# A change to a kernel

A Trainium2 kernel in raw Bass. Each change is traced through the code before it is run; then its result is given, and at the end why.

## The inputs

From the reference program:

~~~python
kernel_name = 'mk_lm_tower_d2_tok_ids512_r4_52a926'
~~~

The reference program's inputs, by name, type and shape:

~~~text
x: int32 [16, 512]
L0_tok_W: float32 [128, 50257]
L0_attn_gru_wih: float32 [4, 384, 128]
L0_attn_gru_whh: float32 [4, 384, 128]
L0_attn_gru_bih: float32 [4, 384]
L0_attn_gru_bhh: float32 [4, 384]
L0_attn_wq: float32 [4, 128, 128]
L0_attn_wk: float32 [4, 128, 128]
L0_attn_wv: float32 [4, 128, 128]
L0_attn_w_beat: float32 [4, 128, 256]
L0_attn_norm_g: float32 [4, 128]
L0_attn_norm_b: float32 [4, 128]
L0_attn_w_mix: float32 [128, 512]
L0_attn_bn_g: float32 [128]
L0_attn_bn_b: float32 [128]
L0_ffn_Wq: float32 [1024, 128]
L0_ffn_bq: float32 [1024]
L0_ffn_keys: float32 [8, 2, 128, 64]
L0_ffn_w_down_embed: float32 [16384, 128]
L0_ffn_w_up_embed: float32 [16384, 128]
L1_attn_gamma: float32 [128]
L1_attn_w_qkv: float32 [128, 1536]
L1_attn_w_out: float32 [512, 128]
L1_ffn_pos_w: float32 [128, 1, 3]
L1_ffn_pos_b: float32 [128]
L1_ffn_qkv_w: float32 [384, 128]
L1_ffn_qkv_b: float32 [384]
L1_ffn_wo_w: float32 [128, 128]
L1_ffn_wo_b: float32 [128]
~~~

## The kernel

This version passes the check below. Parts that the changes do not touch are left out, as marked.

~~~python
from contextlib import ExitStack
import numpy as np
import concourse.bass as bass
from concourse import mybir
ALU = mybir.AluOpType
ACT = mybir.ActivationFunctionType
AX = mybir.AxisListType.X
F32 = mybir.dt.float32
I32 = mybir.dt.int32
U32 = mybir.dt.uint32
P = 128
B, T, D = 16, 512, 128
# ... lines 13 to 19 left out
NEG = -1e30
LN_EPS = 1e-5
H = 8
# ... lines 23 to 25 left out
SLOTS = H * TOP
GROUPS = 4
GS = SLOTS // GROUPS
GELU_A = 0.7978845608028654
GELU_B = GELU_A * 0.044715
# ... lines 31 to 36 stand in the diff
    values = [v if isinstance(v, int) else eng.to_reg(v) for _, v in waits]
    eng.wait_ge(*met)
    for (sem, _), value in zip(waits, values):
        eng.wait_ge(sem, value)
class Steps:
    def __init__(self, eng, sem):
        self.eng, self.sem, self.n = eng, sem, 0
    def restart(self):
        self.eng.sem_clear(self.sem)
        self.n = 0
    def then(self, ins):
        ins.then_inc(self.sem, 1)
        self.n += 1
        self.eng.wait_ge(self.sem, self.n)
    def mark(self, ins):
        ins.then_inc(self.sem, 1)
        self.n += 1
    def wait(self):
        self.wait_lag(0)
    def wait_lag(self, lag):
        if self.n > lag:
            self.eng.wait_ge(self.sem, self.n - lag)
# ... lines 59 to 65 left out
    for _ in range(3):
# ... lines 67 to 73 left out
def layer0(nc, d, hidden):
    with ExitStack() as ctx:
        def sb(name, shape, dt=F32):
            return ctx.enter_context(nc.sbuf_tensor(name, shape, dt))
        def pair(name, shape, dt=F32):
            return [sb(f"{name}_of{j}", shape, dt) for j in range(2)]
        def sem(name):
            return ctx.enter_context(nc.semaphore(name))
# ... lines 82 to 98 left out
        ident = sb("ident", [P, P])
# ... lines 100 to 109 left out
        q_t = sb("q_t", [P, K, P])
        k_t = sb("k_t", [P, K, 2, P])
# ... lines 112 to 132 left out
        h1 = pair("h1", [P, P])
        stats = sb("stats", [P, K + 1, 6])
        mv = sb("mv", [P, K + 1, 2])
        rstd = sb("rstd", [P, K + 1])
        shift = sb("shift", [P, K])
# ... lines 138 to 157 left out
        rows = sb("rows", [P, SLOTS, 2 * P])
# ... lines 159 to 165 left out
        def bank(name):
            return ctx.enter_context(nc.psum_tensor(name, [P, 512], F32))
        nr_bank, z_bank = bank("nr_bank"), bank("z_bank")
        S = [bank(f"S{i}") for i in range(6)]
# ... lines 170 to 173 left out
        weights_in = sem("weights_in")
# ... lines 175 to 237 left out
        LOADS = 16 * (len(consts) + len(spread))
        XG = GATES * K
        block = ctx.enter_context(nc.Block())
        def rounds(eng, round_):
            round_(0, 0, mixing=False, experts=False)
            round_(1, 1, experts=False)
            with eng.Fori(1, TILES // 2 - 1) as i:
                round_(2 * i, 0)
                round_(2 * i + 1, 1)
            round_(TILES - 2, 0)
            round_(TILES - 1, 1, inputs=False)
            round_(TILES, 0, gru=False, inputs=False)
            round_(TILES + 1, 1, gru=False, inputs=False, mixing=False)
# ... lines 251 to 597 left out
        def _(dve):
# ... lines 599 to 626 left out
            def gru_step(n, s, par, dots=None):
# ... lines 628 to 640 left out
                V.scalar_tensor_tensor(np2[:, :, :], np1[:, :, :], 0.5, x_of[:, 2, :, :], ALU.mult, ALU.add).then_inc(n_pre, 1)
# ... lines 642 to 644 left out
                V.tensor_tensor(z_in[:, :, :], by_thread(z_bank[:, 0:KB]), x_of[:, 1, :, :], ALU.add).then_inc(z_pre, 1)
# ... lines 646 to 649 left out
                own.wait()
# ... lines 651 to 654 left out
            def norm_threads(n, par, inputs):
# ... lines 656 to 663 left out
                own.wait()
# ... lines 665 to 667 left out
                own.wait()
                rsqrt(nc, own, rstd[:, 0:w], mv[:, 0:w, 1], nt, w, LN_EPS)
                V.scalar_tensor_tensor(shift[:, :], mv[:, 0:K, 0], -1.0, rstd[:, 0:K], ALU.mult, ALU.mult).then_inc(thr_stats, 1)
# ... lines 671 to 685 left out
            def key_tops(n, g):
# ... lines 687 to 691 left out
                own.wait()
# ... lines 693 to 695 left out
                V.max_index(top_i[:, h, c, :], top_s[:, h, c, :], src).then_inc(key_top, 1)
            def best_pairs(n):
# ... lines 698 to 702 left out
                own.wait()
# ... lines 704 to 707 left out
                own.wait()
            def expert_rows(n, par):
                own.mark(V.tensor_scalar(pos_hi[:, :], pos[:, :], 3, None, ALU.logical_shift_right))
                own.mark(V.tensor_scalar(pos_lo[:, :], pos[:, :], 7, None, ALU.bitwise_and))
                own.wait()
# ... lines 713 to 725 left out
                own.wait()
# ... lines 727 to 741 left out
            def gelu_in_(n, g):
                x = xd[:, g * GS:(g + 1) * GS]
                own.wait()
# ... lines 745 to 747 left out
            def up(n, g, par):
# ... lines 749 to 753 left out
                for j in range(GS):
# ... lines 755 to 760 left out
                    else:
                        own.mark(V.scalar_tensor_tensor(acc[:, :], row, w, acc[:, :], ALU.mult, ALU.add))
                own.wait()
                if g < GROUPS - 1:
                    dve.sem_inc(group_used, 1)
                else:
                    V.tensor_tensor(h1[par][:, :], h1[par][:, :], h_odd[:, :], ALU.add).then_inc(group_used, 1)
            DOTS = {1: (0, (range(0, 3), range(3, 6), range(6, 8))), 2: (0, (range(8, 11), range(11, 14), range(14, 16))),
                    3: (1, (range(0, 3), range(3, 6), range(6, 8))), 4: (1, (range(8, 11), range(11, 14), range(14, 16))),
                    5: (2, (range(0, 3), range(3, 6), range(6, 8))), 6: (2, (range(8, 11), range(11, 14), range(14, 16))),
# ... lines 771 to 777 stand in the diff
                    def dots(i):
# ... lines 779 to 782 left out
                    elif use:
# ... lines 784 to 824 left out
                if mixing:
                    expert_rows(n - 1, odd)
                if experts:
                    up(n - 2, 2, par)
                step(7)
                if experts:
                    gelu_in_(n - 2, 3)
                if mixing:
# ... lines 833 to 838 stand in the diff
            own.mark(V.tensor_tensor(b_in[:, :, 0:2], b_in[:, :, 0:2], b_hid[:, :, 0:2], ALU.add))
            own.mark(V.tensor_copy(b_hn[:, :, :], b_hid[:, :, 2:3].to_broadcast([P, K, B])))
            own.wait()
# ... lines 842 to 852 stand in the diff
            return ctx.enter_context(nc.psum_tensor(name, [P, 512], F32))
        w_qkv = sb("w_qkv", [P, 5, T])
        gamma = sb("gamma", [P, 1])
        rope = sb("rope", [P, 4, T])
        w_out = sb("w_out", [P, 4, P])
        ident = sb("ident1", [P, P])
        conv_w = sb("conv_w", [P, 3])
        conv_b = sb("conv_b", [P, 1])
        f_wqkv = sb("f_wqkv", [P, 3, P])
        f_bqk = sb("f_bqk", [P, 2])
        f_bv = sb("f_bv", [P, P])
# ... lines 864 to 871 stand in the diff
        mv = sb("mv1", [P, CH, 2])
        rstd = sb("rstd1", [P, CH])
# ... lines 874 to 882 stand in the diff
        a_inv = sb("a_inv", [P, H])
        a_p = sb("a_p", [P, 2, T])
        a_pt = sb("a_pt", [P, 2, CH, P])
# ... lines 886 to 899 stand in the diff
        f_s = sb("f_s", [P, 2, T])
        f_e = sb("f_e", [P, 2, T])
        f_p = sb("f_p", [P, 2, T])
        f_pt = sb("f_pt", [P, 2, CH, P])
        f_inv = sb("f_inv", [P, H])
# ... lines 905 to 922 stand in the diff
        proj = sem("proj")
        proj_used = sem("proj_used")
        v_proj = sem("v_proj")
        v_ready = sem("v_ready")
        a_scores = sem("a_scores")
        a_max = sem("a_max")
        a_exp = sem("a_exp")
        a_turned = sem("a_turned")
        a_t_ready = sem("a_t_ready")
        a_pv = sem("a_pv")
        a_norm = sem("a_norm")
        a_o_turned = sem("a_o_turned")
        a_ot_ready = sem("a_ot_ready")
        a_outed = sem("a_outed")
        h1_ready = sem("h1_ready")
        hf_ready = sem("hf_ready")
        uf_ready = sem("uf_ready")
        uf_turned = sem("uf_turned")
        ut_ready = sem("ut_ready")
        xf_ready = sem("xf_ready")
        f_proj = sem("f_proj")
        qf_ready = sem("qf_ready")
        kf_ready = sem("kf_ready")
        f_vproj = sem("f_vproj")
        vf_ready = sem("vf_ready")
        f_scores = sem("f_scores")
        f_first = sem("f_first")
        f_exp = sem("f_exp")
        f_probs = sem("f_probs")
        f_turned = sem("f_turned")
        f_t_ready = sem("f_t_ready")
        f_pv = sem("f_pv")
        f_norm = sem("f_norm")
        f_o_turned = sem("f_o_turned")
        f_ot_ready = sem("f_ot_ready")
        f_outed = sem("f_outed")
        out_ready = sem("out_ready")
        out_stored = sem("out_stored")
        dve_step = sem("dve_step1")
        pool_step = sem("pool_step1")
        rows_of = hidden.rearrange("n p d -> (n p) d").rearrange("(c p b) d -> b p c d", p=P, b=B)
        out_of = out.rearrange("b (c p) d -> b p c d", p=P)
        consts = [(w_qkv, "qkv1"), (gamma, "gamma"), (rope, "rope"), (w_out, "w_out"), (ident, "ident"),
                  (conv_w, "conv_w"), (conv_b, "conv_b"), (f_wqkv, "f_wqkv"), (f_bqk, "f_bqk"), (f_wo, "f_wo"),
                  (parity, "parity")]
# ... lines 968 to 1216 stand in the diff
            V = nc.vector
            def norm(src, dst):
                for c in range(CH):
                    own.mark(V.bn_stats(stats[:, c, :], src[:, c, :]))
                own.wait()
                for c in range(CH):
                    own.mark(V.bn_aggr(mv[:, c, :], stats[:, c, :]))
                own.wait()
                rsqrt(nc, own, rstd[:, :], mv[:, :, 1], nt, CH, LN_EPS)
                for c in range(CH):
                    m = V.tensor_scalar(dst[:, c, :], src[:, c, :], mv[:, c, 0:1], rstd[:, c:c + 1],
                                        ALU.subtract, ALU.mult)
                    if c < CH - 1:
# ... lines 1230 to 1335 stand in the diff
    layer1(nc, d, hidden, out)
# ... lines 1337 to 1399 left out
    step, seq = np.arange(P) // B, np.arange(P) % B
# ... lines 1401 to 1413 left out
    rope = np.stack([cos * DH ** -0.5, sin * DH ** -0.5, cos, sin], axis=1).astype(np.float32)
    head = np.arange(P) // HD
    return {
        "rope": np.tile(rope, (2, 1, 1)),
# ... lines 1418 to 1424 left out
~~~

## The check

Each version is built for the chip and then run in the instruction-level simulator with its race detector on. The run must end, and the outputs must be finite and agree with the reference within bounds. A version can fail by a data race, a semaphore race, a deadlock, NaN or inf, wrong values, a read of memory that it has not written, or a refusal by the build. The simulator fills memory that was never written with NaN and refuses most reads of bytes that still belong to an earlier tile.

## Change 1, to the kernel above

~~~diff
--- before.py
+++ after.py
@@ -31,6 +31,7 @@
 CH = T // P
 UNITS = CH * H
 DH, HD = 64, 16
+F_LAG = 9
 ROPE_THETA = 10000.0
 RSQRT_SEED = float(0x5F3759DF)
 def wait_apart(eng, met, *waits):
@@ -771,7 +772,6 @@
                     7: (3, (range(0, 5), range(5, 11), range(11, 16)))}
             def round_(n, par, gru=True, inputs=True, mixing=True, experts=True):
                 odd = 1 - par
-                own.wait()
                 own.restart()
                 def step(s):
                     g, gaps = DOTS.get(s, (None, None))
@@ -833,6 +833,7 @@
                     expert_probs(n - 1, odd)
                 if experts:
                     up(n - 2, 3, par)
+                own.wait()
             dve.wait_ge(weights_in, LOADS)
             dve.wait_ge(zeroed, 4)
             dve.wait_ge(mask_in, 16)
@@ -842,11 +843,14 @@
             dve.sem_inc(bias_ready, 1)
             moments_of_emb(0)
             make_x(0, 0)
+            own.wait()
             rounds(dve, round_)
 def layer1(nc, d, hidden, out):
     with ExitStack() as ctx:
         def sb(name, shape, dt=F32):
             return ctx.enter_context(nc.sbuf_tensor(name, shape, dt))
+        def pair(name, shape, dt=F32):
+            return [sb(f"{name}_seq{j}", shape, dt) for j in range(2)]
         def sem(name):
             return ctx.enter_context(nc.semaphore(name))
         def bank(name):
@@ -864,8 +868,7 @@
         f_wo = sb("f_wo", [P, P])
         f_bo = sb("f_bo", [P, P])
         parity = sb("parity", [P, 2])
-        h_in = sb("h_in", [P, CH, P])
-        h_a = sb("h_a", [P, CH, P])
+        h_a = pair("h_a", [P, CH, P])
         u_a = sb("u_a", [P, CH, P])
         sq = sb("sq", [P, P])
         stats = sb("stats1", [P, CH, 6])
@@ -874,9 +877,9 @@
         ss = sb("ss", [P, CH])
         nt = sb("nt1", [P, 3, CH])
         xn_t = sb("xn_t", [P, T])
-        q_t = sb("q_t1", [P, 4, T])
-        k_t = sb("k_t1", [P, 4, T])
-        v_a = sb("v_a", [P, CH, T])
+        q_t = pair("q_t", [P, 4, T])
+        k_t = pair("k_t", [P, 4, T])
+        v_a = pair("v_a", [P, CH, T])
         turned = sb("turned", [P, 2, T])
         a_nmax = sb("a_nmax", [P, 2])
         a_sum = sb("a_sum", [P, UNITS])
@@ -886,14 +889,14 @@
         a_o = sb("a_o", [P, T])
         a_ot = sb("a_ot", [P, 4, P])
         h1 = sb("h_mid", [P, CH, P])
-        h_f = sb("h_f", [P, CH, P])
+        h_f = pair("h_f", [P, CH, P])
         u_f = sb("u_f", [P, CH, P])
         u_t = sb("u_t", [P, T + 2])
         x_c = sb("x_c", [P, T])
         x_f = sb("x_f", [P, T])
-        q_f = sb("q_f", [P, T])
-        k_f = sb("k_f", [P, 2, T])
-        v_f = sb("v_f", [P, CH, H, HD + 1])
+        q_f = pair("q_f", [P, T])
+        k_f = pair("k_f", [P, 2, T])
+        v_f = pair("v_f", [P, CH, H, HD + 1])
         top_a = sb("top_a", [P, 2, TOP])
         top_b = sb("top_b", [P, 2, TOP])
         f_nmax = sb("f_nmax", [P, 2])
@@ -905,18 +908,17 @@
         f_o = sb("f_o", [P, P])
         f_ot = sb("f_ot", [P, P])
         f_out = sb("f_out", [P, CH, P])
-        A = [bank("A0"), bank("A1")]
+        SC = [bank(f"SC{i}") for i in range(3)]
         AT, AO = bank("AT"), bank("AO")
-        F = [bank("F0"), bank("F1")]
         FT, FO = bank("FT"), bank("FO")
+        R = bank("R")
         weights_in = sem("weights_in1")
         weights_ready = sem("weights_ready")
         cleared = sem("cleared1")
         h_loaded = sem("h_loaded")
-        h_taken = sem("h_taken")
         squares = sem("squares")
         squares_done = sem("squares_done")
-        rope_ready = sem("rope_ready")
+        rope_added = sem("rope_added")
         u_scaled = sem("u_scaled")
         xn_turned = sem("xn_turned")
         xn_ready = sem("xn_ready")
@@ -968,249 +970,283 @@
         spread = [(f_bv, "f_bv"), (f_bo, "f_bo")]
         LOADS = 16 * (len(consts) + len(spread))
         block = ctx.enter_context(nc.Block())
-        def walk(b, attn, ffn, tasks):
-            for t in range(UNITS + 4):
-                for branch, ends, lag, f in tasks:
-                    if not (attn if branch == "a" else ffn):
+        def there(s):
+            return not isinstance(s, int) or 0 <= s < B
+        def rounds(eng, one):
+            one(0, 0)
+            one(1, 1)
+            with eng.Fori(1, B // 2 - 1) as i:
+                one(2 * i, 0)
+                one(2 * i + 1, 1)
+            for b in range(B - 2, B + 2):
+                one(b, b % 2)
+        def unit_at(b, t, lag):
+            back, u = (lag - t + UNITS - 1) // UNITS if t < lag else 0, (t - lag) % UNITS
+            return b - back, u, back % 2
+        def walk(b, par, tasks, pieces, own=None):
+            if own:
+                own.restart()
+            for t in range(UNITS):
+                for task in tasks:
+                    if task == "piece":
+                        for step, shift, f in pieces:
+                            if step == t and there(b + shift):
+                                f(b + shift, (par + shift) % 2)
                         continue
-                    u = t - lag
-                    if not 0 <= u < UNITS:
+                    branch, ends, lag, f = task
+                    s, u, odd = unit_at(b, t, lag + (UNITS + F_LAG if branch == "f" else 0))
+                    if not there(s) or (ends and u % H != H - 1):
                         continue
-                    if not ends:
-                        f(b if branch == "a" else b - 1, u)
-                    elif u % H == H - 1:
-                        f(b if branch == "a" else b - 1, u // H)
-        def rounds(eng, pre_a, pre_f, tasks, own=None):
-            def one(b, attn, ffn):
-                if own:
-                    own.restart()
-                if attn:
-                    pre_a(b)
-                if ffn:
-                    pre_f(b - 1)
-                walk(b, attn, ffn, tasks)
-            one(0, True, False)
-            one(1, True, True)
-            with eng.Fori(2, B) as b:
-                one(b, True, True)
-            one(B, False, True)
-        def is_(b, v):
-            return isinstance(b, int) and b == v
+                    f(s, u // H if ends else u, (par + odd) % 2)
+            if own:
+                own.wait()
+        def wait(eng, sem, value):
+            if not isinstance(value, int) or value > 0:
+                eng.wait_ge(sem, value)
+        def score_bank(t, branch):
+            return SC[(2 * t + (branch == "f")) % 3]
+        def bank_before(b, x):
+            c = x % 3
+            while True:
+                x -= 3
+                if x < 0:
+                    x = max(y for y in range(2 * UNITS) if y % 3 == c)
+                    b = b - 1
+                    if isinstance(b, int) and b < 0:
+                        return None
+                s, u, _ = unit_at(b, x // 2, UNITS + F_LAG if x % 2 else 0)
+                if there(s):
+                    return (f_exp if x % 2 else a_exp), UNITS * s + u + 1
         @block.sync
         def _(sync):
             for t, name in consts:
                 sync.dma_start(t[tuple(slice(None) for _ in t.shape)], d[name]).then_inc(weights_in, 16)
             for t, name in spread:
                 sync.dma_start(t[:, :], d[name].partition_broadcast(P)).then_inc(weights_in, 16)
-            def load(b):
-                if not is_(b, 0):
-                    sync.wait_ge(h_taken, b)
-                sync.dma_start(h_in[:, :, :], rows_of[b]).then_inc(h_loaded, 16)
-            def store(b):
-                sync.wait_ge(out_ready, CH * (b + 1))
-                sync.dma_start(out_of[b], f_out[:, :, :]).then_inc(out_stored, 16)
-            load(0)
-            load(1)
-            with sync.Fori(2, B) as b:
-                load(b)
-                store(b - 2)
-            store(B - 2)
-            store(B - 1)
+            def load(s, par):
+                wait_apart(sync, (weights_in, LOADS), *(() if isinstance(s, int) and s < 1 else ((h_loaded, 16 * s),)),
+                           *(() if isinstance(s, int) and s < 2 else ((h1_ready, CH * (s - 1)),)))
+                sync.dma_start(h_a[par][:, :, :], rows_of[s]).then_inc(h_loaded, 16)
+            def one(b, par):
+                if there(b + 1):
+                    load(b + 1, 1 - par)
+                if there(b - 2):
+                    sync.wait_ge(out_ready, CH * (b - 1))
+                    sync.dma_start(out_of[b - 2], f_out[:, :, :]).then_inc(out_stored, 16)
+            load(0, 0)
+            rounds(sync, one)
             sync.wait_ge(out_stored, 16 * B)
         @block.gpsimd
         def _(pool):
             pool.memset(u_t[:, :], 0.0).then_inc(cleared, 1)
-            pool.memset(v_f[:, :, :, :], 1.0).then_inc(cleared, 1)
-            def pre_a(b):
-                wait_apart(pool, (weights_in, LOADS), (h_loaded, 16 * (b + 1)),
-                           *(() if is_(b, 0) else ((h1_ready, CH * b),)))
-                pool.tensor_copy(h_a[:, :, :], h_in[:, :, :]).then_inc(h_taken, 1)
-            def pre_f(b):
-                pool.wait_ge(h1_ready, CH * (b + 1))
-                if not is_(b, 0):
-                    pool.wait_ge(out_ready, CH * b)
-                pool.tensor_tensor(h_f[:, :, :], h1[:, :, :], f_bo[:, :].unsqueeze(1).to_broadcast([P, CH, P]), ALU.add
+            for v in v_f:
+                pool.memset(v[:, :, :, :], 1.0).then_inc(cleared, 1)
+            def residual_f(s, par):
+                wait_apart(pool, (weights_in, LOADS), (h1_ready, CH * (s + 1)),
+                           *(() if isinstance(s, int) and s < 2 else ((out_ready, CH * (s - 1)),)))
+                pool.tensor_tensor(h_f[par][:, :, :], h1[:, :, :], f_bo[:, :].unsqueeze(1).to_broadcast([P, CH, P]), ALU.add
                                    ).then_inc(hf_ready, 1)
-            rounds(pool, pre_a, pre_f, [])
+            def rope_adds(s, par):
+                for j in range(4):
+                    for e, dst in enumerate((q_t[par], k_t[par])):
+                        wait_apart(pool, (weights_in, LOADS), (proj_used, 16 * s + 4 * j + 2 * e + 2))
+                        pool.tensor_tensor(dst[:, j, :], dst[:, j, :], turned[:, e, :], ALU.add).then_inc(rope_added, 1)
+            def one(b, par):
+                if there(b - 1):
+                    residual_f(b - 1, 1 - par)
+                if there(b + 1):
+                    rope_adds(b + 1, 1 - par)
+            rope_adds(0, 0)
+            rounds(pool, one)
         @block.tensor
         def _(pe):
-            def pre_a(b):
-                pe.wait_ge(u_scaled, b + 1)
+            def turn_a(s, par):
+                pe.wait_ge(u_scaled, s + 1)
+                wait(pe, v_ready, CH * s)
+                wait(pe, vf_ready, s - 1)
                 for c in range(CH):
-                    m = pe.transpose(A[0][:, c * P:(c + 1) * P], u_a[:, c, :], ident[:, :])
+                    m = pe.transpose(R[:, c * P:(c + 1) * P], u_a[:, c, :], ident[:, :])
                 m.then_inc(xn_turned, 1)
-                pe.wait_ge(xn_ready, b + 1)
-                if not is_(b, 0):
-                    pe.wait_ge(h1_ready, CH * b)
-                banks = [A[1], AT, AO, A[0]]
-                n = 0
-                for j in range(4):
-                    for w in range(4):
-                        n += 1
-                        if n > 4:
-                            pe.wait_ge(proj_used, 16 * b + n - 4)
-                        pe.matmul(banks[w][:, :], w_qkv[:, w, j * P:(j + 1) * P], xn_t[:, :], start=True, stop=True
-                                  ).then_inc(proj, 1)
+            def project(j, w):
+                def f(s, par):
+                    if j == 0 and w == 0:
+                        pe.wait_ge(xn_ready, s + 1)
+                    else:
+                        pe.wait_ge(proj_used, 16 * s + 4 * j + w)
+                    pe.matmul(R[:, :], w_qkv[:, w, j * P:(j + 1) * P], xn_t[:, :], start=True, stop=True
+                              ).then_inc(proj, 1)
+                return f
+            def project_v(c):
+                def f(s, par):
+                    pe.wait_ge(proj_used, 16 * (s + 1))
+                    if c:
+                        pe.wait_ge(v_ready, CH * s + c)
+                    pe.matmul(R[:, :], xn_t[:, c * P:(c + 1) * P], w_qkv[:, 4, :], start=True, stop=True
+                              ).then_inc(v_proj, 1)
+                return f
+            def turn_f(s, par):
+                pe.wait_ge(uf_ready, s + 1)
+                pe.wait_ge(v_ready, CH * min(s + 2, B) if isinstance(s, int) else CH * (s + 2))
                 for c in range(CH):
-                    if c < 4:
-                        pe.wait_ge(proj_used, 16 * b + 13 + c)
-                    pe.matmul(banks[c][:, :], xn_t[:, c * P:(c + 1) * P], w_qkv[:, 4, :], start=True, stop=True
-                              ).then_inc(v_proj, 1)
-            def pre_f(b):
-                pe.wait_ge(uf_ready, b + 1)
-                if not is_(b, 0):
-                    pe.wait_ge(out_ready, CH * b)
+                    m = pe.transpose(R[:, c * P:(c + 1) * P], u_f[:, c, :], ident[:, :])
+                m.then_inc(uf_turned, 1)
+            def f_q(s, par):
+                pe.wait_ge(xf_ready, s + 1)
+                pe.matmul(R[:, :], f_wqkv[:, 0, :], x_f[:, :], start=True, stop=True).then_inc(f_proj, 1)
+            def f_k(s, par):
+                pe.wait_ge(qf_ready, s + 1)
+                pe.matmul(R[:, :], f_wqkv[:, 1, :], x_f[:, :], start=True, stop=True).then_inc(f_proj, 1)
+            def f_vals(s, par):
+                pe.wait_ge(kf_ready, 2 * (s + 1))
                 for c in range(CH):
-                    m = pe.transpose(FT[:, c * P:(c + 1) * P], u_f[:, c, :], ident[:, :])
-                m.then_inc(uf_turned, 1)
-                pe.wait_ge(xf_ready, b + 1)
-                for w in range(2):
-                    pe.matmul(F[w][:, :], f_wqkv[:, w, :], x_f[:, :], start=True, stop=True).then_inc(f_proj, 1)
-                for c in range(CH):
-                    m = pe.matmul(FO[:, c * P:(c + 1) * P], x_f[:, c * P:(c + 1) * P], f_wqkv[:, 2, :],
+                    m = pe.matmul(R[:, c * P:(c + 1) * P], x_f[:, c * P:(c + 1) * P], f_wqkv[:, 2, :],
                                   start=(c == 0), stop=True, skip_group_check=True)
                 m.then_inc(f_vproj, 1)
-            def a_s(b, u):
+            def a_s(s, u, par):
                 c, h = divmod(u, H)
                 rows = slice((h % 2) * DH, (h % 2 + 1) * DH)
                 if u == 0:
-                    pe.wait_ge(v_ready, CH * (b + 1))
-                    pe.wait_ge(rope_ready, b + 1)
-                if u >= 2:
-                    pe.wait_ge(a_exp, UNITS * b + u - 1)
-                pe.matmul(A[u % 2][:, :], q_t[rows, h // 2, c * P:(c + 1) * P], k_t[rows, h // 2, :],
+                    pe.wait_ge(v_ready, CH * (s + 1))
+                    pe.wait_ge(rope_added, 8 * (s + 1))
+                before = bank_before(s, 2 * u)
+                if before:
+                    pe.wait_ge(*before)
+                pe.matmul(score_bank(u, "a")[:, :], q_t[par][rows, h // 2, c * P:(c + 1) * P], k_t[par][rows, h // 2, :],
                           start=True, stop=True).then_inc(a_scores, 1)
-            def a_v(b, u):
+            def a_v(s, u, par):
                 c, h = divmod(u, H)
-                pe.wait_ge(a_t_ready, UNITS * b + u + 1)
-                if h == 0 and u:
-                    pe.wait_ge(a_norm, CH * b + c)
+                pe.wait_ge(a_t_ready, UNITS * s + u + 1)
+                if h == 0:
+                    wait(pe, a_norm, CH * s + c)
                 for j in range(CH):
-                    m = pe.matmul(AO[:, h * DH:(h + 1) * DH], a_pt[:, u % 2, j, :], v_a[:, j, h * DH:(h + 1) * DH],
+                    m = pe.matmul(AO[:, h * DH:(h + 1) * DH], a_pt[:, u % 2, j, :], v_a[par][:, j, h * DH:(h + 1) * DH],
                                   start=(h == 0 and j == 0), stop=(j == CH - 1), skip_group_check=True)
                 m.then_inc(a_pv, 1)
-            def a_turn(b, u):
-                pe.wait_ge(a_exp, UNITS * b + u + 1)
-                if u:
-                    pe.wait_ge(a_t_ready, UNITS * b + u)
-                    if u % H == 1 and u > H:
-                        pe.wait_ge(a_ot_ready, CH * b + u // H)
-                    if u % H == 2 and u > H:
-                        pe.wait_ge(h1_ready, CH * b + u // H)
+            def turn(s, u, bank, src, ready, t_ready, ot_ready, row_ready, turned_):
+                pe.wait_ge(ready, UNITS * s + u + 1)
+                wait(pe, t_ready, UNITS * s + u)
+                if u % H == 1:
+                    wait(pe, ot_ready, CH * s + u // H)
+                if u % H == 2:
+                    wait(pe, row_ready, CH * s + u // H)
                 for j in range(CH):
-                    m = pe.transpose(AT[:, j * P:(j + 1) * P], a_p[:, u % 2, j * P:(j + 1) * P], ident[:, :])
-                m.then_inc(a_turned, 1)
-            def a_end1(b, c):
-                pe.wait_ge(a_norm, CH * b + c + 1)
-                pe.wait_ge(a_t_ready, UNITS * b + min(H * c + 9, UNITS))
+                    m = pe.transpose(bank[:, j * P:(j + 1) * P], src[:, u % 2, j * P:(j + 1) * P], ident[:, :])
+                m.then_inc(turned_, 1)
+            def a_turn(s, u, par):
+                turn(s, u, AT, a_p, a_exp, a_t_ready, a_ot_ready, h1_ready, a_turned)
+            def units_by(s, c, n):
+                v = UNITS * s + H * c + n
+                return min(v, UNITS * B) if isinstance(v, int) else v
+            def a_end1(s, c, par):
+                pe.wait_ge(a_norm, CH * s + c + 1)
+                pe.wait_ge(a_t_ready, units_by(s, c, 9))
                 for j in range(4):
                     m = pe.transpose(AT[:, j * P:(j + 1) * P], a_o[:, j * P:(j + 1) * P], ident[:, :])
                 m.then_inc(a_o_turned, 1)
-            def a_end2(b, c):
-                pe.wait_ge(a_ot_ready, CH * b + c + 1)
-                pe.wait_ge(a_t_ready, UNITS * b + min(H * c + 10, UNITS))
+            def a_end2(s, c, par):
+                pe.wait_ge(a_ot_ready, CH * s + c + 1)
+                pe.wait_ge(a_t_ready, units_by(s, c, 10))
                 for j in range(4):
                     m = pe.matmul(AT[:, 0:P], a_ot[:, j, :], w_out[:, j, :], start=(j == 0), stop=(j == 3))
                 m.then_inc(a_outed, 1)
-            def f_sc(b, u):
+            def f_sc(s, u, par):
                 c, h = divmod(u, H)
                 rows = slice((h // 2) * 32, (h // 2 + 1) * 32)
                 if u == 0:
-                    pe.wait_ge(qf_ready, b + 1)
-                    pe.wait_ge(kf_ready, 2 * (b + 1))
-                    pe.wait_ge(vf_ready, b + 1)
-                if u >= 2:
-                    pe.wait_ge(f_exp, UNITS * b + u - 1)
-                pe.matmul(F[u % 2][:, :], q_f[rows, c * P:(c + 1) * P], k_f[rows, h % 2, :], start=True, stop=True
-                          ).then_inc(f_scores, 1)
-            def f_v(b, u):
+                    pe.wait_ge(qf_ready, s + 1)
+                    pe.wait_ge(kf_ready, 2 * (s + 1))
+                t = (u + F_LAG) % UNITS
+                pe.wait_ge(*bank_before(s + 1 + (u + F_LAG) // UNITS, 2 * t + 1))
+                pe.matmul(score_bank(t, "f")[:, :], q_f[par][rows, c * P:(c + 1) * P], k_f[par][rows, h % 2, :],
+                          start=True, stop=True).then_inc(f_scores, 1)
+            def f_v(s, u, par):
                 c, h = divmod(u, H)
-                pe.wait_ge(f_t_ready, UNITS * b + u + 1)
-                if h == 0 and u:
-                    pe.wait_ge(f_norm, CH * b + c)
+                if u == 0:
+                    pe.wait_ge(vf_ready, s + 1)
+                pe.wait_ge(f_t_ready, UNITS * s + u + 1)
+                if h == 0:
+                    wait(pe, f_norm, CH * s + c)
                 for j in range(CH):
-                    m = pe.matmul(FO[:, h * (HD + 1):(h + 1) * (HD + 1)], f_pt[:, u % 2, j, :], v_f[:, j, h, :],
+                    m = pe.matmul(FO[:, h * (HD + 1):(h + 1) * (HD + 1)], f_pt[:, u % 2, j, :], v_f[par][:, j, h, :],
                                   start=(h == 0 and j == 0), stop=(j == CH - 1), skip_group_check=True)
                 m.then_inc(f_pv, 1)
-            def f_turn(b, u):
-                pe.wait_ge(f_probs, UNITS * b + u + 1)
-                if u:
-                    pe.wait_ge(f_t_ready, UNITS * b + u)
-                    if u % H == 1 and u > H:
-                        pe.wait_ge(f_ot_ready, CH * b + u // H)
-                    if u % H == 2 and u > H:
-                        pe.wait_ge(out_ready, CH * b + u // H)
-                for j in range(CH):
-                    m = pe.transpose(FT[:, j * P:(j + 1) * P], f_p[:, u % 2, j * P:(j + 1) * P], ident[:, :])
-                m.then_inc(f_turned, 1)
-            def f_end1(b, c):
-                pe.wait_ge(f_norm, CH * b + c + 1)
-                pe.wait_ge(f_t_ready, UNITS * b + min(H * c + 9, UNITS))
+            def f_turn(s, u, par):
+                turn(s, u, FT, f_p, f_probs, f_t_ready, f_ot_ready, out_ready, f_turned)
+            def f_end1(s, c, par):
+                pe.wait_ge(f_norm, CH * s + c + 1)
+                pe.wait_ge(f_t_ready, units_by(s, c, 9))
                 pe.transpose(FT[:, 0:P], f_o[:, :], ident[:, :]).then_inc(f_o_turned, 1)
-            def f_end2(b, c):
-                pe.wait_ge(f_ot_ready, CH * b + c + 1)
-                pe.wait_ge(f_t_ready, UNITS * b + min(H * c + 10, UNITS))
+            def f_end2(s, c, par):
+                pe.wait_ge(f_ot_ready, CH * s + c + 1)
+                pe.wait_ge(f_t_ready, units_by(s, c, 10))
                 pe.matmul(FT[:, 0:P], f_ot[:, :], f_wo[:, :], start=True, stop=True).then_inc(f_outed, 1)
+            tasks = [("a", False, 0, a_s), ("f", False, 0, f_sc), "piece", ("a", False, 2, a_v), ("f", False, 3, f_v),
+                     ("a", True, 3, a_end1), ("f", True, 4, f_end1), ("a", True, 4, a_end2), ("f", True, 5, f_end2),
+                     ("a", False, 1, a_turn), ("f", False, 2, f_turn)]
+            pre_a = [(11, 1, turn_a)] + [(12 + 4 * j + w, 1, project(j, w)) for j in range(4) for w in range(4)] \
+                + [(28 + c, 1, project_v(c)) for c in range(CH)]
+            pre_f = [(4, -1, turn_f), (6, -1, f_q), (7, -1, f_k), (8, -1, f_vals)]
             pe.wait_ge(weights_in, LOADS)
             pe.wait_ge(weights_ready, 1)
-            rounds(pe, pre_a, pre_f, [
-                ("a", False, 0, a_s), ("f", False, 0, f_sc), ("a", False, 2, a_v), ("f", False, 2, f_v),
-                ("a", True, 3, a_end1), ("f", True, 3, f_end1), ("a", True, 4, a_end2), ("f", True, 4, f_end2),
-                ("a", False, 1, a_turn), ("f", False, 1, f_turn)])
+            for _, _, f in pre_a:
+                f(0, 0)
+            rounds(pe, lambda b, par: walk(b, par, tasks, pre_a + pre_f))
         @block.scalar
         def _(act):
-            def pre_a(b):
-                act.wait_ge(squares, 2 * b + 1)
+            def squares_a(s, par):
+                act.wait_ge(squares, s + 1)
                 for c in range(CH):
-                    m = nc.scalar.activation(sq[:, :], u_a[:, c, :], ACT.Square, accum_out=ss[:, c:c + 1])
-                    m.then_inc(squares_done, 1)
-                    act.wait_ge(squares_done, CH * b + c + 1)
-                act.wait_ge(xn_turned, b + 1)
-                nc.scalar.copy(xn_t[:, :], A[0][:, :]).then_inc(xn_ready, 1)
-                banks = [A[1], AT, AO, A[0]]
-                for c in range(CH):
-                    act.wait_ge(v_proj, CH * b + c + 1)
-                    nc.scalar.copy(v_a[:, c, :], banks[c][:, :]).then_inc(v_ready, 1)
-            def pre_f(b):
-                act.wait_ge(uf_turned, b + 1)
-                act.wait_ge(cleared, 2)
-                nc.scalar.copy(u_t[:, 1:T + 1], FT[:, :]).then_inc(ut_ready, 1)
-                act.wait_ge(f_proj, 2 * b + 1)
-                act.wait_ge(weights_ready, 1)
-                nc.scalar.activation(q_f[:, :], F[0][:, :], ACT.Identity, bias=f_bqk[:, 0:1], scale=float(D) ** -0.5
+                    nc.scalar.activation(sq[:, :], u_a[:, c, :], ACT.Square, accum_out=ss[:, c:c + 1]).then_inc(squares_done, 1)
+                    act.wait_ge(squares_done, CH * s + c + 1)
+            def turn_a(s, par):
+                act.wait_ge(xn_turned, s + 1)
+                nc.scalar.copy(xn_t[:, :], R[:, :]).then_inc(xn_ready, 1)
+            def project_v(c):
+                def f(s, par):
+                    act.wait_ge(v_proj, CH * s + c + 1)
+                    nc.scalar.copy(v_a[par][:, c, :], R[:, :]).then_inc(v_ready, 1)
+                return f
+            def turn_f(s, par):
+                act.wait_ge(uf_turned, s + 1)
+                nc.scalar.copy(u_t[:, 1:T + 1], R[:, :]).then_inc(ut_ready, 1)
+            def f_q(s, par):
+                act.wait_ge(f_proj, 2 * s + 1)
+                nc.scalar.activation(q_f[par][:, :], R[:, :], ACT.Identity, bias=f_bqk[:, 0:1], scale=float(D) ** -0.5
                                      ).then_inc(qf_ready, 1)
-            def a_e(b, u):
-                act.wait_ge(a_max, UNITS * b + u + 1)
-                if u >= 2:
-                    act.wait_ge(a_turned, UNITS * b + u - 1)
-                nc.scalar.activation(a_p[:, u % 2, :], A[u % 2][:, :], ACT.Exp, bias=a_nmax[:, u % 2:u % 2 + 1],
+            def a_e(s, u, par):
+                act.wait_ge(a_max, UNITS * s + u + 1)
+                wait(act, a_turned, UNITS * s + u - 1)
+                nc.scalar.activation(a_p[:, u % 2, :], score_bank(u, "a")[:, :], ACT.Exp, bias=a_nmax[:, u % 2:u % 2 + 1],
                                      accum_out=a_sum[:, u:u + 1]).then_inc(a_exp, 1)
-            def a_ev(b, u):
-                act.wait_ge(a_turned, UNITS * b + u + 1)
-                if u >= 2:
-                    act.wait_ge(a_pv, UNITS * b + u - 1)
+            def a_ev(s, u, par):
+                act.wait_ge(a_turned, UNITS * s + u + 1)
+                wait(act, a_pv, UNITS * s + u - 1)
                 nc.scalar.copy(a_pt[:, u % 2, :, :], AT[:, :].rearrange("p (j n) -> p j n", j=CH)).then_inc(a_t_ready, 1)
-            def a_end(b, c):
-                act.wait_ge(a_o_turned, CH * b + c + 1)
+            def a_end(s, c, par):
+                act.wait_ge(a_o_turned, CH * s + c + 1)
                 nc.scalar.copy(a_ot[:, :, :], AT[:, :].rearrange("p (j n) -> p j n", j=4)).then_inc(a_ot_ready, 1)
-            def f_e_(b, u):
-                act.wait_ge(f_first, UNITS * b + u + 1)
-                if u >= 2:
-                    act.wait_ge(f_probs, UNITS * b + u - 1)
-                nc.scalar.activation(f_e[:, u % 2, :], F[u % 2][:, :], ACT.Exp, bias=f_nmax[:, u % 2:u % 2 + 1]
-                                     ).then_inc(f_exp, 1)
-            def f_ev(b, u):
-                act.wait_ge(f_turned, UNITS * b + u + 1)
-                if u >= 2:
-                    act.wait_ge(f_pv, UNITS * b + u - 1)
+            def f_e_(s, u, par):
+                act.wait_ge(f_first, UNITS * s + u + 1)
+                wait(act, f_probs, UNITS * s + u - 1)
+                nc.scalar.activation(f_e[:, u % 2, :], score_bank((u + F_LAG) % UNITS, "f")[:, :], ACT.Exp,
+                                     bias=f_nmax[:, u % 2:u % 2 + 1]).then_inc(f_exp, 1)
+            def f_ev(s, u, par):
+                act.wait_ge(f_turned, UNITS * s + u + 1)
+                wait(act, f_pv, UNITS * s + u - 1)
                 nc.scalar.copy(f_pt[:, u % 2, :, :], FT[:, :].rearrange("p (j n) -> p j n", j=CH)).then_inc(f_t_ready, 1)
-            def f_end(b, c):
-                act.wait_ge(f_o_turned, CH * b + c + 1)
+            def f_end(s, c, par):
+                act.wait_ge(f_o_turned, CH * s + c + 1)
                 nc.scalar.copy(f_ot[:, :], FT[:, 0:P]).then_inc(f_ot_ready, 1)
+            tasks = [("a", False, 0, a_e), ("f", False, 0, f_e_), "piece", ("a", True, 3, a_end), ("f", True, 4, f_end),
+                     ("a", False, 1, a_ev), ("f", False, 2, f_ev)]
+            pre_a = [(9, 1, squares_a), (11, 1, turn_a)] + [(28 + c, 1, project_v(c)) for c in range(CH)]
+            pre_f = [(4, -1, turn_f), (6, -1, f_q)]
             nc.scalar.preload_act_table_set("exp_and_others")
-            rounds(act, pre_a, pre_f, [
-                ("a", False, 0, a_e), ("f", False, 0, f_e_), ("a", True, 3, a_end), ("f", True, 3, f_end),
-                ("a", False, 1, a_ev), ("f", False, 1, f_ev)])
+            act.wait_ge(cleared, 3)
+            act.wait_ge(weights_ready, 1)
+            for _, _, f in pre_a:
+                f(0, 0)
+            rounds(act, lambda b, par: walk(b, par, tasks, pre_a + pre_f))
         @block.vector
         def _(dve):
             own = Steps(dve, dve_step)
@@ -1230,106 +1266,111 @@
                         own.mark(m)
                 own.wait()
                 return m
-            def pre_a(b):
-                dve.wait_ge(h_taken, b + 1)
-                norm(h_a, u_a).then_inc(squares, 1)
-                dve.wait_ge(squares, 2 * b + 1)
-                dve.wait_ge(squares_done, CH * (b + 1))
+            def norm_a(s, par):
+                dve.wait_ge(h_loaded, 16 * (s + 1))
+                norm(h_a[par], u_a).then_inc(squares, 1)
+            def scale_a(s, par):
+                dve.wait_ge(squares, s + 1)
+                dve.wait_ge(squares_done, CH * (s + 1))
                 rsqrt(nc, own, rstd[:, :], ss[:, :], nt, CH, 0.0)
                 own.then(V.tensor_scalar(rstd[:, :], rstd[:, :], 1e8, None, ALU.min))
                 for c in range(CH):
-                    m = V.tensor_scalar(u_a[:, c, :], u_a[:, c, :], rstd[:, c:c + 1], None, ALU.mult)
-                    if c < CH - 1:
-                        own.mark(m)
-                m.then_inc(squares, 1)
-                dve.wait_ge(squares, 2 * b + 2)
+                    own.mark(V.tensor_scalar(u_a[:, c, :], u_a[:, c, :], rstd[:, c:c + 1], None, ALU.mult))
                 own.wait()
                 dve.sem_inc(u_scaled, 1)
-                banks = [A[1], AT, AO, A[0]]
-                for j in range(4):
-                    for w in range(4):
-                        dst = (q_t if w < 2 else k_t)[:, j, :] if w % 2 == 0 else turned[:, w // 2, :]
-                        dve.wait_ge(proj, 16 * b + 4 * j + w + 1)
-                        V.tensor_tensor(dst, banks[w][:, :], rope[:, w, :], ALU.mult).then_inc(proj_used, 1)
-                    dve.wait_ge(proj_used, 16 * b + 4 * j + 4)
-                    own.mark(V.tensor_tensor(q_t[:, j, :], q_t[:, j, :], turned[:, 0, :], ALU.add))
-                    own.mark(V.tensor_tensor(k_t[:, j, :], k_t[:, j, :], turned[:, 1, :], ALU.add))
-                    own.wait()
-                dve.sem_inc(rope_ready, 1)
-            def pre_f(b):
-                dve.wait_ge(h1_ready, CH * (b + 1))
+            def rotate(j, w):
+                def f(s, par):
+                    dst = (q_t if w < 2 else k_t)[par][:, j, :] if w % 2 == 0 else turned[:, w // 2, :]
+                    dve.wait_ge(proj, 16 * s + 4 * j + w + 1)
+                    if w % 2:
+                        wait(dve, rope_added, 8 * s + 2 * j + w // 2 - 1)
+                    V.tensor_tensor(dst, R[:, :], rope[:, w, :], ALU.mult).then_inc(proj_used, 1)
+                return f
+            def norm_f(s, par):
+                dve.wait_ge(h1_ready, CH * (s + 1))
                 norm(h1, u_f).then_inc(uf_ready, 1)
-                dve.wait_ge(ut_ready, b + 1)
+            def convolve(s, par):
+                dve.wait_ge(ut_ready, s + 1)
                 own.then(V.tensor_scalar(x_c[:, :], u_t[:, 0:T], conv_w[:, 0:1], conv_b[:, 0:1], ALU.mult, ALU.add))
                 own.then(V.scalar_tensor_tensor(x_c[:, :], u_t[:, 1:T + 1], conv_w[:, 1:2], x_c[:, :], ALU.mult, ALU.add))
                 own.then(V.scalar_tensor_tensor(x_c[:, :], u_t[:, 2:T + 2], conv_w[:, 2:3], x_c[:, :], ALU.mult, ALU.add))
                 V.tensor_tensor(x_f[:, :], x_c[:, :], u_t[:, 1:T + 1], ALU.add).then_inc(xf_ready, 1)
-                dve.wait_ge(f_proj, 2 * b + 2)
+            def f_k(s, par):
+                dve.wait_ge(f_proj, 2 * s + 2)
                 for e in range(2):
-                    V.tensor_scalar(k_f[:, e, :], F[1][:, :], f_bqk[:, 1:2], parity[:, e:e + 1], ALU.add, ALU.mult
+                    V.tensor_scalar(k_f[par][:, e, :], R[:, :], f_bqk[:, 1:2], parity[:, e:e + 1], ALU.add, ALU.mult
                                     ).then_inc(kf_ready, 1)
-                dve.wait_ge(f_vproj, b + 1)
-                V.tensor_tensor(v_f[:, :, :, 0:HD], FO[:, :].rearrange("p (c h e) -> p c h e", c=CH, h=H),
+            def f_vals(s, par):
+                dve.wait_ge(f_vproj, s + 1)
+                V.tensor_tensor(v_f[par][:, :, :, 0:HD], R[:, :].rearrange("p (c h e) -> p c h e", c=CH, h=H),
                                 f_bv[:, :].rearrange("p (h e) -> p h e", h=H).unsqueeze(1).to_broadcast([P, CH, H, HD]),
                                 ALU.add).then_inc(vf_ready, 1)
-            def a_m(b, u):
-                dve.wait_ge(a_scores, UNITS * b + u + 1)
-                if u >= 2:
-                    dve.wait_ge(a_exp, UNITS * b + u - 1)
-                V.tensor_reduce(a_nmax[:, u % 2:u % 2 + 1], A[u % 2][:, :], AX, ALU.max, negate=True).then_inc(a_max, 1)
-            def f_top(b, u):
-                s, pq = F[u % 2][:, :], u % 2
-                wait_apart(dve, (weights_in, LOADS), (f_scores, UNITS * b + u + 1))
-                own.then(V.max(top_a[:, pq, :], s))
-                own.mark(V.match_replace(f_s[:, pq, :], top_a[:, pq, :], s, NEG))
-                if u >= 2:
-                    dve.wait_ge(f_exp, UNITS * b + u - 1)
+            def a_m(s, u, par):
+                dve.wait_ge(a_scores, UNITS * s + u + 1)
+                wait(dve, a_exp, UNITS * s + u - 1)
+                V.tensor_reduce(a_nmax[:, u % 2:u % 2 + 1], score_bank(u, "a")[:, :], AX, ALU.max, negate=True
+                                ).then_inc(a_max, 1)
+            def f_max1(s, u, par):
+                wait_apart(dve, (weights_in, LOADS), (f_scores, UNITS * s + u + 1))
+                own.mark(V.max(top_a[:, u % 2, :], score_bank((u + F_LAG) % UNITS, "f")[:, :]))
+            def f_strike1(s, u, par):
+                pq = u % 2
+                own.wait()
+                own.mark(V.match_replace(f_s[:, pq, :], top_a[:, pq, :], score_bank((u + F_LAG) % UNITS, "f")[:, :], NEG))
+                wait(dve, f_exp, UNITS * s + u - 1)
                 own.mark(V.tensor_scalar(f_nmax[:, pq:pq + 1], top_a[:, pq, 0:1], -1.0, None, ALU.mult))
+            def f_max2(s, u, par):
                 own.wait()
                 dve.sem_inc(f_first, 1)
-                own.then(V.max(top_b[:, pq, :], f_s[:, pq, :]))
-                own.then(V.match_replace(f_s[:, pq, :], top_b[:, pq, :], f_s[:, pq, :], NEG))
-            def f_mask(b, u):
+                own.then(V.max(top_b[:, u % 2, :], f_s[:, u % 2, :]))
+                own.mark(V.match_replace(f_s[:, u % 2, :], top_b[:, u % 2, :], f_s[:, u % 2, :], NEG))
+            def f_mask(s, u, par):
                 pq = u % 2
-                dve.wait_ge(f_exp, UNITS * b + u + 1)
-                if u >= 2:
-                    dve.wait_ge(f_turned, UNITS * b + u - 1)
+                own.wait_lag(2)
+                dve.wait_ge(f_exp, UNITS * s + u + 1)
+                wait(dve, f_turned, UNITS * s + u - 1)
                 V.scalar_tensor_tensor(f_p[:, pq, :], f_s[:, pq, :], 0.1 * NEG, f_e[:, pq, :], ALU.is_le, ALU.mult
                                        ).then_inc(f_probs, 1)
-            def a_n(b, c):
-                dve.wait_ge(a_pv, UNITS * b + H * (c + 1))
+            def a_n(s, c, par):
+                dve.wait_ge(a_pv, UNITS * s + H * (c + 1))
                 own.then(V.reciprocal(a_inv[:, :], a_sum[:, c * H:(c + 1) * H]))
-                if not is_(c, 0):
-                    dve.wait_ge(a_o_turned, CH * b + c)
+                wait(dve, a_o_turned, CH * s + c)
                 V.tensor_tensor(a_o[:, :].rearrange("p (h e) -> p h e", h=H), AO[:, :].rearrange("p (h e) -> p h e", h=H),
                                 a_inv[:, :].unsqueeze(2).to_broadcast([P, H, DH]), ALU.mult).then_inc(a_norm, 1)
-            def a_h(b, c):
-                dve.wait_ge(a_outed, CH * b + c + 1)
-                if c == 0 and not is_(b, 0):
-                    dve.wait_ge(hf_ready, b)
-                V.tensor_tensor(h1[:, c, :], AT[:, 0:P], h_a[:, c, :], ALU.add).then_inc(h1_ready, 1)
-            def f_n(b, c):
-                dve.wait_ge(f_pv, UNITS * b + H * (c + 1))
+            def a_h(s, c, par):
+                dve.wait_ge(a_outed, CH * s + c + 1)
+                if c == 0:
+                    wait(dve, hf_ready, s)
+                V.tensor_tensor(h1[:, c, :], AT[:, 0:P], h_a[par][:, c, :], ALU.add).then_inc(h1_ready, 1)
+            def f_n(s, c, par):
+                dve.wait_ge(f_pv, UNITS * s + H * (c + 1))
                 acc = FO[:, 0:H * (HD + 1)].rearrange("p (h e) -> p h e", h=H)
                 own.then(V.reciprocal(f_inv[:, :].unsqueeze(2), acc[:, :, HD:HD + 1]))
+                wait(dve, f_o_turned, CH * s + c)
                 V.tensor_tensor(f_o[:, :].rearrange("p (h e) -> p h e", h=H), acc[:, :, 0:HD],
                                 f_inv[:, :].unsqueeze(2).to_broadcast([P, H, HD]), ALU.mult).then_inc(f_norm, 1)
-            def f_h(b, c):
-                dve.wait_ge(f_outed, CH * b + c + 1)
+            def f_h(s, c, par):
+                dve.wait_ge(f_outed, CH * s + c + 1)
                 if c == 0:
-                    dve.wait_ge(hf_ready, b + 1)
-                    if not is_(b, 0):
-                        dve.wait_ge(out_stored, 16 * b)
-                V.tensor_tensor(f_out[:, c, :], FT[:, 0:P], h_f[:, c, :], ALU.add).then_inc(out_ready, 1)
+                    dve.wait_ge(hf_ready, s + 1)
+                    wait(dve, out_stored, 16 * s)
+                V.tensor_tensor(f_out[:, c, :], FT[:, 0:P], h_f[par][:, c, :], ALU.add).then_inc(out_ready, 1)
+            tasks = [("f", False, 0, f_max1), ("a", False, 0, a_m), ("f", False, 0, f_strike1), ("f", False, 1, f_mask),
+                     ("f", False, 0, f_max2), ("a", True, 4, a_h), ("f", True, 5, f_h),
+                     ("a", True, 2, a_n), ("f", True, 3, f_n), "piece"]
+            pre_a = [(8, 1, norm_a), (10, 1, scale_a)] \
+                + [(12 + 4 * j + w, 1, rotate(j, w)) for j in range(4) for w in range(4)]
+            pre_f = [(3, -1, norm_f), (5, -1, convolve), (7, -1, f_k), (8, -1, f_vals)]
             dve.wait_ge(weights_in, LOADS)
             own.mark(V.tensor_scalar(w_qkv[:, :, :], w_qkv[:, :, :], gamma[:, 0:1], float(D) ** 0.5, ALU.mult, ALU.mult))
             own.mark(V.tensor_scalar(f_bqk[:, 0:1], f_bqk[:, 0:1], float(D) ** -0.5, None, ALU.mult))
             own.wait()
             dve.sem_inc(weights_ready, 1)
-            dve.wait_ge(cleared, 2)
-            rounds(dve, pre_a, pre_f, [
-                ("a", False, 0, a_m), ("f", False, 0, f_top), ("a", True, 4, a_h), ("f", True, 4, f_h),
-                ("f", False, 0, f_mask), ("a", True, 2, a_n), ("f", True, 2, f_n)], own)
+            dve.wait_ge(cleared, 3)
+            for _, _, f in pre_a:
+                f(0, 0)
+            own.wait()
+            rounds(dve, lambda b, par: walk(b, par, tasks, pre_a + pre_f, own))
 def build(nc, d, out):
     hidden = nc.dram_tensor("hidden", (TILES, P, D), F32, kind="Internal").ap()
     layer0(nc, d, hidden)
~~~

### Trace

1. Hunks in order.
 - Constant `F_LAG = 9`.
 - layer0: `own.wait()` moves from before `own.restart()` to the end of `round_`; one more precedes `rounds`.
 - layer1 buffers: `pair`; `h_in` goes; `h_a, q_t, k_t, v_a, h_f, q_f, k_f, v_f` double.
 - PSUM: `A`, `F` become `SC` (3 banks) and `R`.
 - Semaphores: `h_taken`, `rope_ready` go; `rope_added` comes.
 - Walk helpers: `there`, `rounds`, `unit_at`, `walk`, `bank_before`.
 - Sync: loads go straight into `h_a`. Pool: `residual_f`, `rope_adds`.
 - PE, ACT: tasks plus pieces; f runs 41 steps behind a.
 - DVE: `f_top` splits into `f_max1`, `f_strike1`, `f_max2`; `f_mask` gets `own.wait_lag(2)`.

2. layer0 restart. Is a clear ever unordered with increments? Each round ends in `own.wait()` and the next opens with `own.restart()`; round 0 follows the `own.wait()` after `make_x(0, 0)`. All marks have landed before each clear. In layer1, `walk` ends with `own.wait()`, and the prelude has its own.

3. Space. PSUM: 3 + AT, AO, FT, FO + R = 8 banks of 8. The SBUF growth is 8+8+8 KiB for q_t, k_t, v_a, plus 2+4+2.1 KiB for q_f, k_f, v_f, plus 2 KiB for h_f; h_a's second copy replaces `h_in`. That is about 34 KiB; the printed layer1 tiles come to roughly 140 KiB, under the 208 usable.

4. `unit_at`. Round 1, t=9, lag 41: back = 1, u = 0, so s=0 starts. Round 17, t=8: back = (33+31)//32 = 2, u = -33 % 32 = 31, s=15. The last `f_h` (lag 46, u=31) is at round 17, t=13. `range(B - 2, B + 2)` covers rounds 14..17; Fori covers 2..13, where all b-2 and b+1 are valid.

5. Score banks. Can PE overwrite a bank still being read? x=19 in round 1 is bank 1; x=16 is a at t=8 of s=1: wait `a_exp` 41. Round 0, x=6: 3 is an absent f, 0 is a unit 0: `a_exp` 1. Across rounds, from round 2 on, x=0 waits for y=63, f at t=31. `f_exp` follows `f_first`, which follows `own.wait()` over both DVE readers. Closed by `pe.wait_ge(*before)` and its f twin.

6. Bank R. Round b: `turn_f` (4) waits `v_ready` for samples through b; `f_q` waits `xf_ready`, `f_k` `qf_ready`, `f_vals` `kf_ready`; `turn_a(b+1)` waits `vf_ready` b, which is `f_vals(b-1)`; projections wait `xn_ready`, then `proj_used` 16s+4j+w; `project_v` waits the full `proj_used`, then `v_ready`. Every previous reader is named.

7. Rope adds. Pool waits `proj_used` 16s+4j+2e+2: both products exist. DVE overwrites `turned[e]` after `rope_added` 8s+2j+e-1, exactly add (j-1, e). `a_s` waits 8(s+1). Operands are SBUF only, legal for GpSimd. The q_t copy of s+1 was last read by `a_s` of s-1 in round s-1; `proj` comes from later matmuls, and the Trainium skill's TensorE page has matmuls completing in program order.

8. Other pairs. `v_f` of s=b-1 is written at step 8 of round b; s-2's last `f_v` (31+44=75) was round b-1, step 11. `h_a` reload waits `h1_ready` CH*(s-1), which covers `a_h` of s-2. `h_f` waits `out_ready` CH*(s-1). `cleared` reaches 3 from one plus two memsets, and both readers wait for 3.

9. AT and FT. Does a turn overwrite an ending? Unit 1 of s+1 waits `ot_ready` CH*(s+1), the c=3 ending of s; unit 2 waits the row semaphore. `a_end1` at step 8c+10 waits 8c+9 turns, the one issued a step earlier. `units_by` caps the last sample at 512.

10. Deadlock. PE step 11 `turn_a` needs DVE step 10, which needs ACT step 9 squares. PE step 4 `turn_f` needs `norm_f` at DVE step 3, after `a_h` there, fed by PE step 3. Each cross-engine need points to an earlier step or an earlier task in the same step. Sync's store(b-2) needs step 13 of round b, and `f_h(b-1, 0)` is at step 21. No cycle appears.

11. `f_mask` and `own.wait_lag(2)`. Its operand `f_s[:, pq, :]` was last written by `own.mark(V.match_replace(... top_b ...))` in `f_max2` one step earlier. In a middle step the DVE order is `f_max1` (mark), `f_strike1` (`own.wait()`, then two marks), `f_mask`. The lag of 2 skips just the two strike marks, and the strike's `own.wait()` has already covered the match_replace. Safe there. At a round's start n=3 after the strike, and the walk's closing wait covered the previous round.

12. Does that hold at the end, when the strike is absent? Round 17, t=8: unit 31 of s=15 runs `f_max1`, `f_strike1`, `f_max2`; the last two counts are `own.then(V.max(top_b...))` at N-1 and the unwaited match_replace at N. After it at t=8: `f_n` has u=(8-44)%32=28, not an end; the a tasks and pieces have s of 16 or more, absent. So no further own operation.

 At t=9, `f_max1` and `f_strike1` give s=16, u=0, absent. `f_mask` (lag 42) gives s=15, u=31, present. `own.wait_lag(2)` then waits for N-2, long reached.

13. Does another wait order it? `f_exp` 512 comes from ACT after `f_first`, which is incremented before both `f_max2` operations. `f_turned` 510 concerns unit 29, masked earlier. Neither follows match_replace N. The round's closing `own.wait()` comes after the read. So `scalar_tensor_tensor` reads `f_s[:, 1, :]` while match_replace writes it in place, with no semaphore between. The Trainium skill's VectorE page says that the pipeline drain does not make a same-engine read-after-write safe. No instruction lies between them on DVE either, only waits.

14. Ranking. The unordered read-after-write lies in the fixed program, on every schedule, in round B+1 at t=9; values may even come out right if the `f_exp` wait lasts long enough. Nothing earlier fails in the printed lines. The forecast is that the race detector reports `f_s` between match_replace and `f_mask` for the last unit of the last sequence.

Verdict before the run: it fails with a data race (chance of passing: 10 in 100).

### Result

The version failed with a data race.

~~~text
RaceCondition: Single-core race (core 0)
READ(f_s) without proper synchronization with prior op WRITE(f_s) which is DVE instruction #30868, but this READ is only synchronized with DVE instructions through #30867.
Prior Instruction I-22623 : DVE MatchReplace wait:S[dve_step1]>=45 out=[dt.float32@f_s_set+512:[[1024, 128], [1, 512]]] in=[dt.float32@top_b_set+8:[[16, 128], [1, 8]], dt.float32@f_s_set+512:[[1024, 128], [1, 512]]] imm_value=-1e+30  update:S[dve_step1]++1
Current Instruction I-22627 : DVE TensorScalarPtr wait:S[f_turned]>=510 out=[dt.float32@f_p_set+512:[[1024, 128], [1, 512]]] in=[dt.float32@f_s_set+512:[[1024, 128], [1, 512]], -100000000000000010000000000000, dt.float32@f_e_set+512:[[1024, 128], [1, 512]]] op0=AluOpType.is_le reverse0=False op1=AluOpType.mult reverse1=False apply_transpose=False is_tensor_scalar_addr=False is_scalar_tensor_tensor=True is_tensor_tensor_scan=False negate_second_output=False  update:S[f_probs]++1
~~~

## Trying a fix

Steps 12 and 13 found this. The `wait:S[dve_step1]>=45` stands on the prior MatchReplace; its own increment is one later. The current TensorScalarPtr is `f_mask` for unit 31 (`f_turned` 510). A lag of 2 there skips DVE #30868. Only this mask has no strike before it.

~~~diff
--- before.py
+++ after.py
@@ -1327,5 +1327,5 @@
             def f_mask(s, u, par):
                 pq = u % 2
-                own.wait_lag(2)
+                own.wait_lag(0 if isinstance(s, int) and s == B - 1 and u == UNITS - 1 else 2)
                 dve.wait_ge(f_exp, UNITS * s + u + 1)
                 wait(dve, f_turned, UNITS * s + u - 1)
~~~

The last mask now waits for every counted DVE step, the second `match_replace` included. Its round is unrolled, so `s` is a plain integer and the test holds there alone. Every other mask keeps its lag of 2 behind two strike marks. The wait is on increments already issued, so it adds no deadlock. The run stopped in the last round, so only the final `f_n`, `f_h` and store, and the comparison of values, could still hide a fault. Chance of passing: 90 in 100.

The patched version passed the check.

The run confirms that the race on `f_s` is gone and that no second fault shows under the check; the patched version was not run on a chip. More than the final `f_n`, `f_h` and store was still open before it: the last unit's `f_turn`, `f_ev` and `f_v`, and the endings `f_end1` and `f_end2` of the last row, all come after the mask at which the first run stopped. The patch cures the fault: the last mask now waits for the write it reads. All other masks keep `own.wait_lag(2)`, so the change gives up only the lag of one unit. Restoring `own.then` on the second `match_replace` would also mend it, with a full wait in each unit.

## Why change 1 failed

A write that is only marked must be covered by a wait or an explicit drain before its bytes are read, on the same engine too. Before the change `own.then` on the second `match_replace` did that. The Trainium skill's VectorE page says that the drain does not make a same-engine read-after-write safe; its measured stale reads are a scalar operand and a tail read. This full-row read was not run on a chip, so actual harm is unclear.

The trace in hindsight. The forecast before the first run was right. Steps 12 and 13 decided it, and they hold: the strike is absent, the lag stops at N-2, and neither semaphore wait covers the `match_replace`. By recount N is 46.

The patched version differs only in the lag of that one unit. Its pass agrees, under the check, with what the trace concluded on banks, space, rope adds, double buffers and deadlock. Step 14's remark that values may come out right was not tested, since the run stopped at the race.

To carry over. When a full wait becomes a lagged wait, find the trips, at the end of the pipeline above all, where the instructions that the lag counts are absent, and check that the last write is still covered there.
